# A change to a kernel

A Trainium2 kernel in Tile for eight cores. Each change is traced through the code before it is run; then its result is given, and at the end why.

## The inputs

From the reference program:

~~~python
kernel_name = 'mk_seq_postln_d1_jaxref_r4_bf6818'
~~~

The reference program's inputs, by name, type and shape, before any split over the cores:

~~~text
L0_attn_x: bfloat16 [4, 2048, 256]
L0_attn_Wqkv: bfloat16 [768, 256]
L0_attn_bqkv: bfloat16 [768]
L0_attn_Wpre: bfloat16 [16, 16]
L0_attn_Wpost: bfloat16 [16, 16]
L0_attn_Wout: bfloat16 [256, 256]
L0_attn_bout: bfloat16 [256]
L0_ffn_ln_gamma: bfloat16 [256]
L0_ffn_ln_beta: bfloat16 [256]
L0_ffn_mu: bfloat16 [256, 16, 16]
L0_ffn_scale: bfloat16 [1]
L0_ffn_w1: bfloat16 [16, 256, 64]
L0_ffn_b1: bfloat16 [16, 64]
L0_ffn_w2: bfloat16 [16, 64, 256]
L0_ffn_b2: bfloat16 [16, 256]
~~~

## The kernel

This version passes the check below. Parts that the changes do not touch are left out, as marked.

~~~python
import contextlib
import ml_dtypes
import numpy as np
import concourse.bass as bass
from concourse import mybir
from concourse.kernels.custom_comms.operand import get_peer_info
from concourse.libnrt import ArmIdentity
BF = mybir.dt.bfloat16
F32 = mybir.dt.float32
ACT = mybir.ActivationFunctionType
ALU = mybir.AluOpType
AX = mybir.AxisListType.X
POOL = mybir.EngineType.Pool
N = 2048
C = 256
OWN = 1024
NBLK = 8
NHB = 16
NSTEP = 128
LAG = 2
Z_LO, Z_HI, S_MAX2 = 1e-25, 1e30, 900.0
QK_SCALE = 0.25
LN_EPS = 1e-5
BATCH = ("core_a", "core_b")
def input_shard_spec():
    return {"L0_attn_x": (BATCH, None, None)}
def _peer(arm, rank):
    me = arm.logical
    to = next(
        k for k in (ArmIdentity(i, n=128) for i in range(128)) if k.logical == me - me % 8 + rank
    )
    return get_peer_info(arm.pa, to.pa)
def kernel(tc, ins, outs):
    nc = tc.nc
    nc_allow = nc.allow_low_precision(reason="bf16 operands")
    with nc_allow, nc.allow_non_contiguous_dma(reason="small weight layouts"):
        _body(tc, ins, outs)
def _body(tc, ins, outs):
    nc = tc.nc
    V, S, G, T = nc.vector, nc.scalar, nc.gpsimd, nc.tensor
# ... lines 41 to 46 left out
    fr = np.arange(N, dtype=np.float32)[None, :] * inv[:, None]
    cos_d = nc.inline_tensor(np.tile(np.cos(fr), (16, 1)).astype(bf), name="cos_t")
    sin_d = nc.inline_tensor(np.tile(np.sin(fr), (16, 1)).astype(bf), name="sin_t")
# ... lines 50 to 56 left out
    gath = [nc.dram_tensor(f"gath{b}", [8, 128, C], BF) for b in range(NBLK)]
    st = contextlib.ExitStack()
    with st:
        cp = st.enter_context(tc.sbuf_pool(name="const", bufs=1))
        keep = st.enter_context(tc.sbuf_pool(name="keep", bufs=1))
        xs = keep.tile([128, 16, C], BF, name="xs")
        xv = x[0, :, :]
        cs = cp.tile([128, 392], BF, name="cs")
        wq = cp.tile([128, 6, C], BF, name="wq")
        brow = cp.tile([1, 1024], BF, name="brow")
        wpp = cp.tile([16, 32], BF, name="wpp")
        cos_s = keep.tile([128, N], BF, name="cos_s")
        sin_s = keep.tile([128, N], BF, name="sin_s")
# ... lines 70 to 72 left out
        for k, (base, o) in enumerate(((own, 0), (own, 512), (oth, 0), (oth, 512))):
# ... lines 74 to 78 left out
            if k == 0:
                nc.sync.dma_start(out=cos_s[:, 0:OWN], in_=cos_d[:, bass.ds(own, OWN)])
                nc.scalar.dma_start(out=sin_s[:, 0:OWN], in_=sin_d[:, bass.ds(own, OWN)])
        nc.sync.dma_start(out=cos_s[:, OWN:N], in_=cos_d[:, bass.ds(oth, OWN)])
        nc.scalar.dma_start(out=sin_s[:, OWN:N], in_=sin_d[:, bass.ds(oth, OWN)])
        G.dma_start(out=brow[:, 0:768], in_=ins["L0_attn_bqkv"][:].unsqueeze(0))
        G.dma_start(out=wpp[:, 0:16], in_=ins["L0_attn_Wpre"][:, :].rearrange("g h -> h g"))
        G.dma_start(out=wpp[:, 16:32], in_=ins["L0_attn_Wpost"][:, :].rearrange("g h -> h g"))
        G.dma_start(out=brow[:, 768:1024], in_=ins["L0_attn_bout"][:].unsqueeze(0))
        ident = cs[:, 0:128]
        mask8 = cs[:, 128:136]
        e16 = cs[0:16, 136:264]
        e8 = cs[0:8, 264:392]
        wo = cp.tile([128, 2, C], BF, name="wo")
        nc.sync.dma_start(out=wo[:], in_=ins["L0_attn_Wout"][:, :].rearrange("(t p) c -> p t c", p=128))
        vecs = cp.tile([128, 2, C], BF, name="vecs")
        for i, nm in enumerate(["L0_ffn_ln_gamma", "L0_ffn_ln_beta"]):
            G.dma_start(out=vecs[:, i, :], in_=ins[nm][:].partition_broadcast(128))
        gam_b, bet_b = (vecs[:, i, :] for i in range(2))
        scl = cp.tile([128, 1], BF, name="scl")
        G.dma_start(out=scl[:], in_=ins["L0_ffn_scale"][:].partition_broadcast(128))
        mu = cp.tile([128, 2, C], BF, name="mu")
        G.dma_start(out=mu[:], in_=ins["L0_ffn_mu"][:, :, :].rearrange("(c p) e s -> p c (e s)", p=128))
        w1 = cp.tile([128, 2, 16, 64], BF, name="w1")
        for c in range(2):
            G.dma_start(
                out=w1[:, c], in_=ins["L0_ffn_w1"][:, c * 128 : (c + 1) * 128, :].rearrange("e p h -> p e h")
            )
        w2 = cp.tile([128, 8, C], BF, name="w2")
# ... lines 108 to 110 left out
        b1r = cp.tile([8, 128], BF, name="b1r")
        G.dma_start(out=b1r[:], in_=ins["L0_ffn_b1"][:, :].rearrange("(k e) h -> k (e h)", e=2))
        b2r = cp.tile([8, 2, C], BF, name="b2r")
        G.dma_start(out=b2r[:], in_=ins["L0_ffn_b2"][:, :].rearrange("(c e) d -> e c d", c=2))
        kT = keep.tile([128, 2, N], BF, name="kT")
        qT = keep.tile([128, 2, OWN], BF, name="qT")
        vv = keep.tile([128, 16, C], BF, name="vv")
        xT = keep.tile([128, 2, N], BF, name="xT")
        x1a = xT[:].rearrange("p c n -> p (c n)").bitcast(F32).rearrange("p (b c) -> p b c", c=C)
        xn1 = keep.tile([128, NBLK, C + 1], BF, name="xn1")
        dsp = cos_s[:].rearrange("p (b c) -> p b c", c=C)
        cmb = sin_s[:].rearrange("p (b e n) -> p b e n", e=2, n=128)
        zc = keep.tile([128, NBLK], F32, name="zc")
        wT = cp.tile([128, 2, 2, 2, 16, 8], BF, name="wT")
        wvT = cp.tile([128, 2, C], BF, name="wvT")
        wpb = cp.tile([128, 32], BF, name="wpb")
        bqk = cp.tile([128, 4], F32, name="bqk")
        brp = cp.tile([1, 2, 2, 16, 8], BF, name="brp")
        wblk = cp.tile([128, 16, 8], BF, name="wblk")
        muu = cp.tile([128, 2, C], BF, name="muu")
        woT = cp.tile([128, 2, C], BF, name="woT")
        b1T = cp.tile([128, 8], F32, name="b1T")
        b2x = cp.tile([128, 2, C], F32, name="b2x")
        sclf = cp.tile([128, 2], F32, name="sclf")
        mhalf = cp.tile([128, 2], F32, name="mhalf")
        epsc = cp.tile([128, 1], F32, name="epsc")
        ones1 = cp.tile([1, 128], BF, name="ones1")
        onesf = cp.tile([128, 1], F32, name="onesf")
        part = keep.tile([128, 2, C + 2], F32, name="part")
        hbd = keep.tile([128, 8, 32], BF, name="hbd")
        zall = keep.tile([128, NSTEP], F32, name="zall")
        V.memset(ones1[:], 1.0)
        V.memset(mhalf[:], -0.5)
        V.memset(epsc[:], LN_EPS)
        V.memset(onesf[:], 1.0)
        G.memset(xn1[:, :, C : C + 1], 1.0)
        G.memset(part[:, :, C + 1 : C + 2], 0.0)
        G.memset(hbd[:], 0.0)
        qp = st.enter_context(tc.sbuf_pool(name="qp", bufs=2))
        pp = st.enter_context(tc.sbuf_pool(name="pp", bufs=4))
        ap_ = st.enter_context(tc.sbuf_pool(name="ap", bufs=2))
        ep = st.enter_context(tc.sbuf_pool(name="ep", bufs=2))
        psL = st.enter_context(tc.psum_pool(name="psL", bufs=2))
        psA = st.enter_context(tc.psum_pool(name="psA", bufs=2))
        psO = st.enter_context(tc.psum_pool(name="psO", bufs=1))
        psM = st.enter_context(tc.psum_pool(name="psM", bufs=1))
        def w_tr(t):
            ps = psA.tile([128, 2, 128], BF, name="pa")
            for c in range(2):
                T.transpose(ps[:, c, :], wq[:, t, c * 128 : (c + 1) * 128], ident)
            if t < 4:
                s_, hh = t // 2, (t % 2) * 8
                for c in range(2):
                    (V.tensor_copy if c == 0 else S.copy)(
                        wT[:, c, s_, :, hh : hh + 8, :],
                        ps[:, c, :].rearrange("p (h t d) -> p t h d", h=8, t=2),
                    )
            else:
                S.copy(wvT[:, :, (t - 4) * 128 : (t - 3) * 128], ps[:])
        def x_tr(tg):
            ps = psA.tile([128, 2, 2, 128], BF, name="pa")
            for c in range(2):
                for t in range(2):
                    T.transpose(ps[:, c, t, :], xs[:, tg * 2 + t, c * 128 : (c + 1) * 128], ident)
            (V.tensor_copy if tg % 2 == 0 else S.copy)(
                xT[:, :, tg * 256 : (tg + 1) * 256], ps[:].rearrange("p c t n -> p c (t n)")
            )
        def proj(s_, ch, dst, E, lo=0, hi=512, rk=None):
            if rk is None:
                rk = ep.tile([128, 2, 512], BF, name="rk", bufs=2)
                ps = psL.tile([128, 2, 512], F32, name="lg")
                for t in range(2):
                    for c in range(2):
                        T.matmul(
                            ps[:, t],
                            lhsT=wT[:, c, s_, t].rearrange("p h d -> p (h d)"),
                            rhs=xT[:, c, ch * 512 : (ch + 1) * 512],
                            start=c == 0,
                            stop=c == 1,
                        )
                    S.activation(rk[:, t, :], ps[:, t], ACT.Identity, bias=bqk[:, s_ * 2 + t : s_ * 2 + t + 1])
            n = hi - lo
            sl = slice(ch * 512 + lo, ch * 512 + hi)
            ta = ep.tile([128, 2, 512], BF, name="ta", bufs=2)
            tb = ep.tile([128, 2, 512], BF, name="tb", bufs=2)
            E.tensor_tensor(
                out=ta[:, :, 0:n],
                in0=rk[:, :, lo:hi],
                in1=cos_s[:, sl].unsqueeze(1).to_broadcast([128, 2, n]),
                op=ALU.mult,
            )
            for t in range(2):
                E.tensor_tensor(out=tb[:, t, 0:n], in0=rk[:, 1 - t, lo:hi], in1=sin_s[:, sl], op=ALU.mult)
            E.tensor_tensor(out=dst[:, 0, sl], in0=ta[:, 0, 0:n], in1=tb[:, 0, 0:n], op=ALU.subtract)
            E.tensor_tensor(out=dst[:, 1, sl], in0=ta[:, 1, 0:n], in1=tb[:, 1, 0:n], op=ALU.add)
            return rk
        qm, Pt, Wz, at, oacc, osb = {}, {}, {}, {}, {}, {}
        def qmix(qt, qsl, E, s0=0, s1=16):
            for c in range(2):
                E.tensor_tensor(
                    out=qt[:, c, s0:s1],
                    in0=qsl[:, c, s0 * 8 : s1 * 8]
                    .rearrange("p (s i) -> p s i", i=8)
                    .unsqueeze(2)
                    .to_broadcast([128, s1 - s0, 16, 8]),
                    in1=wpb[:, 0:16].unsqueeze(1).unsqueeze(3).to_broadcast([128, s1 - s0, 16, 8]),
                    op=ALU.mult,
                )
        def make_qmix(blk):
            qm[blk] = qp.tile([128, 2, 16, 16, 8], BF, name="qmix")
            qmix(qm[blk], qT[:, :, blk * 128 : (blk + 1) * 128], G)
        for t in (0, 1):
            w_tr(t)
        for s_ in range(2):
# ... lines 225 to 227 left out
        ps = psM.tile([128, 512], F32, name="pm")
        T.matmul(ps[:, 0:32], lhsT=e16, rhs=wpp[:], start=True, stop=True)
        for s_ in range(2):
# ... lines 231 to 244 left out
        qm[0] = qp.tile([128, 2, 16, 16, 8], BF, name="qmix")
        qmix(qm[0], qT[:, :, 0:128], V, 0, 4)
        for t in (2, 3):
            w_tr(t)
        proj(1, 0, kT, V)
        for ch in (1, 2, 3):
            x_tr(2 * ch)
            x_tr(2 * ch + 1)
            proj(1, ch, kT, V if ch < 3 else G)
        V.tensor_tensor(
            out=wblk[:],
            in0=wpb[:, 16:32].unsqueeze(2).to_broadcast([128, 16, 8]),
            in1=mask8.unsqueeze(1).to_broadcast([128, 16, 8]),
            op=ALU.mult,
        )
        for s0 in (4, 8, 12):
            qmix(qm[0], qT[:, :, 0:128], G, s0, s0 + 4)
        w_tr(4)
        w_tr(5)
        def v_proj(j2):
            ps = psM.tile([128, 2, C], F32, name="pm")
            for j in range(2):
                jc = j2 * 2 + j
                for c in range(2):
                    T.matmul(
                        ps[:, j],
                        lhsT=xT[:, c, jc * 128 : (jc + 1) * 128],
                        rhs=wvT[:, c, :],
                        start=c == 0,
                        stop=False,
                    )
                T.matmul(ps[:, j], lhsT=ones1[:], rhs=brow[:, 512:768], start=False, stop=True)
            V.tensor_copy(vv[:, j2 * 2 : j2 * 2 + 2, :], ps[:])
        def prep_wout():
            for o in range(2):
                ps = psM.tile([128, 2, 128], BF, name="pm")
                for c in range(2):
                    T.transpose(ps[:, c, :], wo[:, o, c * 128 : (c + 1) * 128], ident)
                V.tensor_copy(woT[:, :, o * 128 : (o + 1) * 128], ps[:])
        def prep_mu():
            V.tensor_copy(sclf[:, 0:1], scl[:])
            V.tensor_tensor(out=sclf[:, 1:2], in0=sclf[:, 0:1], in1=sclf[:, 0:1], op=ALU.mult)
            ps = psM.tile([128, 2, 2, 128], BF, name="pm")
            for e in range(2):
                for c in range(2):
                    T.transpose(ps[:, e, c, :], mu[:, c, e * 128 : (e + 1) * 128], ident)
            muT = ep.tile([128, 2, C], F32, name="ta", bufs=2)
            V.tensor_copy(muT[:], ps[:].rearrange("p e c d -> p e (c d)"))
            nr = ep.tile([128, 4], F32, name="nr", bufs=1)
            sq = ep.tile([128, C], F32, name="sq", bufs=1)
            for e in range(2):
                S.activation(sq[:], muT[:, e], ACT.Square, accum_out=nr[:, e : e + 1])
            V.tensor_scalar(out=nr[:, 0:2], in0=nr[:, 0:2], scalar1=1e-24, scalar2=None, op0=ALU.max)
            G.tensor_tensor(out=nr[:, 2:4], in0=nr[:, 0:2], in1=mhalf[:], op=ALU.pow)
            mub = ep.tile([128, 2, C], BF, name="mub", bufs=1)
            for e in range(2):
                V.tensor_scalar(
                    out=mub[:, e], in0=muT[:, e], scalar1=nr[:, 2 + e : 3 + e], scalar2=None, op0=ALU.mult
                )
            ps = psM.tile([128, 2, 2, 128], BF, name="pm")
            for c in range(2):
                for e in range(2):
                    T.transpose(ps[:, c, e, :], mub[:, e, c * 128 : (c + 1) * 128], ident)
            V.tensor_copy(muu[:], ps[:].rearrange("p c e n -> p c (e n)"))
        def prep_ffn():
            ps = psM.tile([128, 2, C], F32, name="pm")
            for c in range(2):
                T.matmul(ps[:, c, :], lhsT=e8, rhs=b2r[:, c, :], start=True, stop=True)
            V.tensor_copy(b2x[:], ps[:])
            ps = psM.tile([128, 128], BF, name="pm")
            T.transpose(ps[:, 0:8], b1r[:], ident[0:8, 0:8])
            V.tensor_copy(b1T[:], ps[:, 0:8])
        lt = {}
        def z_to_w(z):
            rz = pp.tile([128, 1], F32, name="rz")
            V.reciprocal(rz[:], z)
            wz = pp.tile([128, 128], BF, name="wz")
            V.tensor_scalar(
                out=wz[:], in0=wblk[:].rearrange("p g i -> p (g i)"), scalar1=rz[:], scalar2=None, op0=ALU.mult
            )
            return wz
        def qk_mm(dst, qt, s, q):
            for c in range(2):
                T.matmul(
                    dst,
                    lhsT=qt[:, c, s].rearrange("p g i -> p (g i)"),
                    rhs=kT[:, c, q * 512 : (q + 1) * 512],
                    start=c == 0,
                    stop=c == 1,
                )
        def qk(n, q):
            blk, s = n // 16, n % 16
            if q == 0:
                Pt[n] = pp.tile([128, N], BF, name="P")
                Wz[n] = pp.tile([128, 2], F32, name="zz")
            if q % 2 == 0:
                lt[0] = psL.tile([128, 1024], F32, name="lg")
            o = (q % 2) * 512
            qk_mm(lt[0][:, o : o + 512], qm[blk], s, q)
            if q % 2 == 1:
                h = q // 2
                S.activation(
                    Pt[n][:, h * 1024 : (h + 1) * 1024],
                    lt[0][:],
                    ACT.Exp,
                    scale=QK_SCALE,
                    accum_out=Wz[n][:, h : h + 1],
                )
            if q == 3:
                zz = Wz[n]
                V.tensor_tensor(out=zall[:, n : n + 1], in0=zz[:, 0:1], in1=zz[:, 1:2], op=ALU.add)
                Wz[n] = z_to_w(zall[:, n : n + 1])
        def post_mm(P, wz, a, s, jq):
            pa = psA.tile([128, 512], F32, name="pa")
            for jl in range(4):
                jc = jq * 4 + jl
                T.matmul(
                    pa[:, jl * 128 : (jl + 1) * 128],
                    lhsT=P[:, jc * 128 : (jc + 1) * 128],
                    rhs=wz[:],
                    start=True,
                    stop=True,
                )
            V.tensor_copy(
                a[:, jq * 4 : (jq + 1) * 4, :, s * 8 : (s + 1) * 8],
                pa[:].rearrange("p (j g i) -> p j g i", j=4, g=16),
            )
        def post(m, jq):
            hb, s = m // 8, m % 8
            if s == 0 and jq == 0:
                at[hb] = ap_.tile([128, 16, 16, 64], BF, name="at")
            post_mm(Pt[m], Wz[m], at[hb], s, jq)
        def av_mm(oa, a, gp, jq):
            for jl in range(4):
                jc = jq * 4 + jl
                T.matmul(
                    oa[:, gp].rearrange("p a d -> p (a d)"),
                    lhsT=a[:, jc, 2 * gp : 2 * gp + 2, :].rearrange("p a i -> p (a i)"),
                    rhs=vv[:, jc, gp * 32 : (gp + 1) * 32],
                    start=jc == 0,
                    stop=jc == 15,
                )
        def av_out(oa, ob, b2):
            for a in range(2):
                S.copy(ob[b2 * 64 : (b2 + 1) * 64, :, a, :], oa[a * 64 : (a + 1) * 64, :, a, :])
        def av(hb, gp, jq):
            if gp == 0 and jq == 0:
                oacc[hb] = psO.tile([128, 8, 2, 16], F32, name="oacc")
            av_mm(oacc[hb], at[hb], gp, jq)
            if gp == 7 and jq == 3:
                blk, b2 = hb // 2, hb % 2
                if b2 == 0:
                    osb[blk] = ep.tile([128, 8, 2, 16], BF, name="osb")
                av_out(oacc[hb], osb[blk], b2)
        def epilogue(osb_, bsl, fb=None):
            def at_blk(t):
                return t[:, bsl, :].rearrange("p o c -> p (o c)")
            ob = osb_[:].rearrange("p g a d -> p (g a d)")
            pt = psM.tile([128, 2, 128], BF, name="pm")
            for c in range(2):
                T.transpose(pt[:, c, :], ob[:, c * 128 : (c + 1) * 128], ident)
            oT = ep.tile([128, 2, 128], BF, name="oT")
            S.copy(oT[:], pt[:])
            py = psM.tile([128, C], F32, name="pm")
            T.matmul(py[:], lhsT=ones1[:], rhs=brow[:, 768:1024], start=True, stop=False)
            for c in range(2):
                T.matmul(py[:], lhsT=oT[:, c, :], rhs=woT[:, c, :], start=False, stop=c == 1)
            r = ep.tile([128, C], F32, name="r")
            V.tensor_tensor(out=r[:], in0=py[:], in1=at_blk(xs), op=ALU.add)
            mv = ep.tile([128, 16], F32, name="mv")
            V.bn_stats(mv[:, 0:6], r[:])
            V.bn_aggr(mv[:, 6:8], mv[:, 0:6])
            mean, var = mv[:, 6:7], mv[:, 7:8]
            V.tensor_scalar(out=mv[:, 8:9], in0=var, scalar1=1.0 + LN_EPS, scalar2=LN_EPS * LN_EPS, op0=ALU.mult, op1=ALU.add)
            V.tensor_scalar(out=mv[:, 9:10], in0=var, scalar1=LN_EPS, scalar2=None, op0=ALU.add)
            G.tensor_tensor(out=mv[:, 10:12], in0=mv[:, 8:10], in1=mhalf[:], op=ALU.pow)
            t = ep.tile([128, C], F32, name="t")
            V.scalar_tensor_tensor(out=t[:], in0=r[:], scalar=mean, in1=gam_b, op0=ALU.subtract, op1=ALU.mult)
            xn = xn1[:, bsl, 0:C].rearrange("p o c -> p (o c)")
            V.scalar_tensor_tensor(out=xn, in0=t[:], scalar=mv[:, 10:11], in1=bet_b, op0=ALU.mult, op1=ALU.add)
            pu = psM.tile([128, 2, 128], BF, name="pm")
            for c in range(2):
                T.transpose(pu[:, c, :], xn[:, c * 128 : (c + 1) * 128], ident)
            xuT = ep.tile([128, 2, 128], BF, name="xuT")
            V.tensor_copy(xuT[:], pu[:])
            jk = ep.tile([128, C], F32, name="jk", bufs=1)
            S.activation(jk[:], xn, ACT.Square, accum_out=mv[:, 12:13])
            V.tensor_scalar(out=mv[:, 13:14], in0=mv[:, 12:13], scalar1=1e-24, scalar2=None, op0=ALU.max)
            G.tensor_tensor(out=mv[:, 14:15], in0=mv[:, 13:14], in1=mhalf[:, 0:1], op=ALU.pow)
            V.tensor_tensor(out=mv[:, 15:16], in0=mv[:, 14:15], in1=sclf[:, 0:1], op=ALU.mult)
            pl = psM.tile([128, C], F32, name="pm")
            for c in range(2):
                T.matmul(pl[:], lhsT=xuT[:, c, :], rhs=muu[:, c, :], start=c == 0, stop=c == 1)
            zcb = zc[:, bsl]
            if fb is None:
                ex = at_blk(dsp)
                S.activation(ex, pl[:], ACT.Exp, scale=mv[:, 15:16], accum_out=zcb)
            else:
                identf, lgT, nsl = fb
                lgn = ep.tile([128, C], F32, name="t")
                V.tensor_scalar(out=lgn[:], in0=pl[:], scalar1=mv[:, 15:16], scalar2=None, op0=ALU.mult)
                mx = ep.tile([128, 2], F32, name="mx")
                V.tensor_reduce(out=mx[:, 0:1], in_=lgn[:], axis=AX, op=ALU.max)
                V.tensor_scalar(out=mx[:, 1:2], in0=mx[:, 0:1], scalar1=-1.0, scalar2=None, op0=ALU.mult)
                exf = ep.tile([128, C], BF, name="exf")
                S.activation(exf[:], lgn[:], ACT.Exp, bias=mx[:, 1:2], accum_out=zcb)
                ex = exf[:]
                pt = psM.tile([128, 2, 128], F32, name="pm")
# ... lines 453 to 455 left out
            pc = psM.tile([128, 2, 128], BF, name="pm")
# ... lines 457 to 459 left out
            V.tensor_scalar(
                out=at_blk(x1a), in0=r[:], scalar1=mean, scalar2=mv[:, 11:12], op0=ALU.subtract, op1=ALU.mult
            )
        for n in range(NSTEP + LAG):
            if n < NSTEP and n % 16 == 4 and n // 16 + 1 < NBLK:
                make_qmix(n // 16 + 1)
            m = n - LAG
            for q in range(4):
                if n < NSTEP:
                    qk(n, q)
                if m >= 0:
                    post(m, q)
                if m >= 8:
                    av(m // 8 - 1, m % 8, q)
            if n < 8:
                v_proj(n)
            if n == 1:
                proj(0, 0, qT, V, 128, 512, rk0)
            if n == 12:
                prep_wout()
            if n == 14:
                prep_mu()
            if n == 28:
                prep_ffn()
            if n == 10:
                proj(0, 1, qT, V)
            if m >= 16 and m % 16 == 7:
                epilogue(osb[m // 16 - 1], bass.ds(m // 16 - 1, 1))
        for gp in range(8):
            for q in range(4):
                av(NHB - 1, gp, q)
        fl = ep.tile([128, NSTEP + 4], F32, name="fl", bufs=1)
        V.tensor_scalar(out=fl[:, 0:NSTEP], in0=zall[:], scalar1=Z_LO, scalar2=None, op0=ALU.is_ge)
        V.scalar_tensor_tensor(
            out=fl[:, 0:NSTEP], in0=zall[:], scalar=Z_HI, in1=fl[:, 0:NSTEP], op0=ALU.is_le, op1=ALU.mult
        )
        V.tensor_scalar(out=fl[:, NSTEP : NSTEP + 1], in0=sclf[:, 1:2], scalar1=S_MAX2, scalar2=None, op0=ALU.is_le)
        V.tensor_reduce(out=fl[:, NSTEP + 1 : NSTEP + 2], in_=fl[:, 0 : NSTEP + 1], axis=AX, op=ALU.add)
        pf = psA.tile([128, 512], F32, name="pa")
        T.matmul(pf[0:1, 0:1], lhsT=fl[:, NSTEP + 1 : NSTEP + 2], rhs=onesf[:], start=True, stop=True)
        flag = ep.tile([1, 1], mybir.dt.int32, name="flag", bufs=1)
        V.tensor_scalar(
            out=flag[:], in0=pf[0:1, 0:1], scalar1=128.0 * (NSTEP + 1) - 0.5, scalar2=None, op0=ALU.is_lt
        )
        fv = nc.values_load(flag[0:1, 0:1], min_val=0, max_val=1)
        epilogue(osb[NBLK - 1], bass.ds(NBLK - 1, 1))
        def slots():
            for e in range(2):
                ps = psL.tile([128, 1024], F32, name="lg")
                for b in range(NBLK):
                    T.matmul(
                        ps[:, 0 : C + 1],
                        lhsT=dsp[:, b, e * 128 : (e + 1) * 128],
                        rhs=xn1[:, b, :],
                        start=b == 0,
                        stop=b == NBLK - 1,
                    )
                (V.tensor_copy if e == 0 else S.copy)(part[:, e, 0 : C + 1], ps[:, 0 : C + 1])
        slots()
        def fallback():
            identf = ep.tile([128, 128], F32, name="identf", bufs=1)
            V.tensor_copy(identf[:], ident)
            lgT = ap_.tile([128, 2, OWN], F32, name="at")
            a = ap_.tile([128, 16, 16, 64], BF, name="at")
            with tc.For_i(0, NBLK, 1) as blk:
                qt = qp.tile([128, 2, 16, 16, 8], BF, name="qmix")
                qmix(qt, qT[:, :, bass.ds(blk * 128, 128)], G)
                ob = ep.tile([128, 8, 2, 16], BF, name="osb")
                for s in range(16):
                    lgs = [psL.tile([128, 1024], F32, name="lg") for _ in range(2)]
                    mz = pp.tile([128, 8], F32, name="mz")
# ... lines 531 to 536 left out
                    P = pp.tile([128, N], BF, name="P")
# ... lines 538 to 550 left out
                    if s % 8 == 7:
                        oa = psO.tile([128, 8, 2, 16], F32, name="oacc")
# ... lines 553 to 557 left out
            mcol = ep.tile([128, 2], F32, name="mx")
            V.tensor_reduce(out=part[:, :, C + 1], in_=lgT[:], axis=AX, op=ALU.max)
            V.tensor_scalar(out=mcol[:], in0=part[:, :, C + 1], scalar1=-1.0, scalar2=None, op0=ALU.mult)
            et = pp.tile([128, 2, OWN], BF, name="P")
            for e in range(2):
                S.activation(et[:, e], lgT[:, e], ACT.Exp, bias=mcol[:, e : e + 1])
            for b in range(NBLK):
                pt = psM.tile([128, 2, 128], BF, name="pm")
# ... lines 566 to 571 left out
        peer = keep.tile([128, 2, C + 2], F32, name="peer")
        ob = xs[:, 8:16, :]
        outf = out[:, :, :].rearrange("b n c -> (b n) c")
        with tc.collective(
            replica_groups=[list(range(8))], shared_outs=[peer[:]] + [g[:, :, :] for g in gath], sems=1 + NBLK
        ) as cc:
# ... lines 578 to 589 left out
            mg = ep.tile([128, 8, 2], F32, name="mg", bufs=1)
# ... lines 591 to 600 left out
            si = ep.tile([128, 2, C], BF, name="si", bufs=1)
# ... lines 602 to 613 left out
            siT = ep.tile([128, 2, C], BF, name="siT", bufs=1)
            pt = psA.tile([128, 2, 2, 128], BF, name="pa")
# ... lines 616 to 619 left out
            ph = psM.tile([128, 8, 64], F32, name="pm")
# ... lines 621 to 629 left out
            hs = ep.tile([128, 8, 32], F32, name="hs", bufs=1)
# ... lines 631 to 639 left out
            so = ep.tile([128, 2, C], BF, name="so", bufs=1)
            for e in range(2):
                ps = psA.tile([128, 512], F32, name="pa")
                for k in range(4):
# ... lines 644 to 650 left out
                    )
                V.tensor_tensor(out=so[:, e, :], in0=ps[:, 0:C], in1=b2x[:, e, :], op=ALU.add)
            rzc = ep.tile([128, NBLK], F32, name="rzc", bufs=1)
            V.reciprocal(rzc[:], zc[:])
            for b2 in range(NBLK // 2):
                w = ep.tile([128, 2, 8], F32, name="fw", bufs=2)
                w2_ = ep.tile([128, 3, 2], F32, name="fw2", bufs=2)
                rr = ep.tile([128, 2, C], F32, name="ta", bufs=2)
                for i in range(2):
                    b = b2 * 2 + i
                    pool, nm = (psL, "lg") if i else (psA, "pa")
                    ps = pool.tile([128, 512], F32, name=nm)
                    for e in range(2):
                        T.matmul(ps[:, 0:C], lhsT=cmb[:, b, e, :], rhs=so[:, e, :], start=e == 0, stop=e == 1)
                    V.scalar_tensor_tensor(
                        out=rr[:, i], in0=ps[:, 0:C], scalar=rzc[:, b : b + 1], in1=x1a[:, b, :], op0=ALU.mult, op1=ALU.add
                    )
                    V.bn_stats(w[:, i, 0:6], rr[:, i])
                    V.bn_aggr(w[:, i, 6:8], w[:, i, 0:6])
                S.activation(w2_[:, 0], w[:, :, 7], ACT.Sqrt, bias=epsc[:])
                V.reciprocal(w2_[:, 1], w2_[:, 0])
                V.scalar_tensor_tensor(
                    out=w2_[:, 2], in0=w[:, :, 6], scalar=-1.0, in1=w2_[:, 1], op0=ALU.mult, op1=ALU.mult
                )
                for i in range(2):
                    b = b2 * 2 + i
                    S.activation(
                        ob[:, b, :],
                        rr[:, i],
                        ACT.Identity,
                        scale=w2_[:, 1, i : i + 1],
                        bias=w2_[:, 2, i : i + 1],
                    )
            for b4 in range(2):
                nc.sync.dma_start(
                    out=outf[b4 * 512 : (b4 + 1) * 512, :].rearrange("(t p) c -> p t c", p=128),
                    in_=ob[:, b4 * 4 : (b4 + 1) * 4, :],
                )
            for arm in tc.SwitchCoreId([POOL], n=128):
                me = arm.logical % 8
                if me != 0:
                    pi = _peer(arm, 0)
                    for b in range(NBLK):
                        cc.remote_dma(
                            gath[b][me, :, :],
                            ob[:, b, :],
                            remote_sem=sem_g[b],
                            pid=pi.peer_pid,
# ... lines 699 to 710 left out
~~~

## The check

Each version is built for the chip and then run in the instruction-level simulator with its race detector on. The run must end, and the outputs must be finite and agree with the reference within bounds. A version can fail by a data race, a semaphore race, a deadlock, NaN or inf, wrong values, a read of memory that it has not written, or a refusal by the build. The simulator fills memory that was never written with NaN and refuses most reads of bytes that still belong to an earlier tile. Tile gives a tile its slot at its first write; tiles of one tag take their slots in the order in which the code first writes them, while other ready work may be reordered; a deadlock over slots is found when the kernel is built.

## Change 1, to the kernel above

~~~diff
--- before.py
+++ after.py
@@ -84,6 +84,8 @@
         G.dma_start(out=brow[:, 0:768], in_=ins["L0_attn_bqkv"][:].unsqueeze(0))
         G.dma_start(out=wpp[:, 0:16], in_=ins["L0_attn_Wpre"][:, :].rearrange("g h -> h g"))
         G.dma_start(out=wpp[:, 16:32], in_=ins["L0_attn_Wpost"][:, :].rearrange("g h -> h g"))
+        scl = cp.tile([128, 1], BF, name="scl")
+        G.dma_start(out=scl[:], in_=ins["L0_ffn_scale"][:].partition_broadcast(128))
         G.dma_start(out=brow[:, 768:1024], in_=ins["L0_attn_bout"][:].unsqueeze(0))
         ident = cs[:, 0:128]
         mask8 = cs[:, 128:136]
@@ -95,8 +97,6 @@
         for i, nm in enumerate(["L0_ffn_ln_gamma", "L0_ffn_ln_beta"]):
             G.dma_start(out=vecs[:, i, :], in_=ins[nm][:].partition_broadcast(128))
         gam_b, bet_b = (vecs[:, i, :] for i in range(2))
-        scl = cp.tile([128, 1], BF, name="scl")
-        G.dma_start(out=scl[:], in_=ins["L0_ffn_scale"][:].partition_broadcast(128))
         mu = cp.tile([128, 2, C], BF, name="mu")
         G.dma_start(out=mu[:], in_=ins["L0_ffn_mu"][:, :, :].rearrange("(c p) e s -> p c (e s)", p=128))
         w1 = cp.tile([128, 2, 16, 64], BF, name="w1")
@@ -131,7 +131,7 @@
         woT = cp.tile([128, 2, C], BF, name="woT")
         b1T = cp.tile([128, 8], F32, name="b1T")
         b2x = cp.tile([128, 2, C], F32, name="b2x")
-        sclf = cp.tile([128, 2], F32, name="sclf")
+        gamf = cp.tile([128, C], F32, name="gamf")
         mhalf = cp.tile([128, 2], F32, name="mhalf")
         epsc = cp.tile([128, 1], F32, name="epsc")
         ones1 = cp.tile([1, 128], BF, name="ones1")
@@ -142,6 +142,8 @@
         V.memset(ones1[:], 1.0)
         V.memset(mhalf[:], -0.5)
         V.memset(epsc[:], LN_EPS)
+        cgam = cp.tile([128, 1], F32, name="cgam")
+        V.memset(cgam[:], (1.0 + LN_EPS) ** -0.5)
         V.memset(onesf[:], 1.0)
         G.memset(xn1[:, :, C : C + 1], 1.0)
         G.memset(part[:, :, C + 1 : C + 2], 0.0)
@@ -155,7 +157,8 @@
         psO = st.enter_context(tc.psum_pool(name="psO", bufs=1))
         psM = st.enter_context(tc.psum_pool(name="psM", bufs=1))
         def w_tr(t):
-            ps = psA.tile([128, 2, 128], BF, name="pa")
+            pool, nm = (psM, "pm") if t % 2 else (psO, "oacc")
+            ps = pool.tile([128, 2, 128], BF, name=nm)
             for c in range(2):
                 T.transpose(ps[:, c, :], wq[:, t, c * 128 : (c + 1) * 128], ident)
             if t < 4:
@@ -168,32 +171,32 @@
             else:
                 S.copy(wvT[:, :, (t - 4) * 128 : (t - 3) * 128], ps[:])
         def x_tr(tg):
-            ps = psA.tile([128, 2, 2, 128], BF, name="pa")
+            ps = psL.tile([128, 2, 2, 128], BF, name="lg")
             for c in range(2):
                 for t in range(2):
                     T.transpose(ps[:, c, t, :], xs[:, tg * 2 + t, c * 128 : (c + 1) * 128], ident)
-            (V.tensor_copy if tg % 2 == 0 else S.copy)(
+            (V.tensor_copy if tg == 0 else S.copy)(
                 xT[:, :, tg * 256 : (tg + 1) * 256], ps[:].rearrange("p c t n -> p c (t n)")
             )
         def proj(s_, ch, dst, E, lo=0, hi=512, rk=None):
             if rk is None:
                 rk = ep.tile([128, 2, 512], BF, name="rk", bufs=2)
-                ps = psL.tile([128, 2, 512], F32, name="lg")
                 for t in range(2):
+                    ps = psA.tile([128, 512], F32, name="pa")
                     for c in range(2):
                         T.matmul(
-                            ps[:, t],
+                            ps[:],
                             lhsT=wT[:, c, s_, t].rearrange("p h d -> p (h d)"),
                             rhs=xT[:, c, ch * 512 : (ch + 1) * 512],
                             start=c == 0,
                             stop=c == 1,
                         )
-                    S.activation(rk[:, t, :], ps[:, t], ACT.Identity, bias=bqk[:, s_ * 2 + t : s_ * 2 + t + 1])
+                    S.activation(rk[:, t, :], ps[:], ACT.Identity, bias=bqk[:, s_ * 2 + t : s_ * 2 + t + 1])
             n = hi - lo
             sl = slice(ch * 512 + lo, ch * 512 + hi)
             ta = ep.tile([128, 2, 512], BF, name="ta", bufs=2)
             tb = ep.tile([128, 2, 512], BF, name="tb", bufs=2)
-            E.tensor_tensor(
+            V.tensor_tensor(
                 out=ta[:, :, 0:n],
                 in0=rk[:, :, lo:hi],
                 in1=cos_s[:, sl].unsqueeze(1).to_broadcast([128, 2, n]),
@@ -201,8 +204,8 @@
             )
             for t in range(2):
                 E.tensor_tensor(out=tb[:, t, 0:n], in0=rk[:, 1 - t, lo:hi], in1=sin_s[:, sl], op=ALU.mult)
-            E.tensor_tensor(out=dst[:, 0, sl], in0=ta[:, 0, 0:n], in1=tb[:, 0, 0:n], op=ALU.subtract)
-            E.tensor_tensor(out=dst[:, 1, sl], in0=ta[:, 1, 0:n], in1=tb[:, 1, 0:n], op=ALU.add)
+            V.tensor_tensor(out=dst[:, 0, sl], in0=ta[:, 0, 0:n], in1=tb[:, 0, 0:n], op=ALU.subtract)
+            V.tensor_tensor(out=dst[:, 1, sl], in0=ta[:, 1, 0:n], in1=tb[:, 1, 0:n], op=ALU.add)
             return rk
         qm, Pt, Wz, at, oacc, osb = {}, {}, {}, {}, {}, {}
         def qmix(qt, qsl, E, s0=0, s1=16):
@@ -250,7 +253,7 @@
         for ch in (1, 2, 3):
             x_tr(2 * ch)
             x_tr(2 * ch + 1)
-            proj(1, ch, kT, V if ch < 3 else G)
+            proj(1, ch, kT, V if ch == 2 else G)
         V.tensor_tensor(
             out=wblk[:],
             in0=wpb[:, 16:32].unsqueeze(2).to_broadcast([128, 16, 8]),
@@ -281,9 +284,8 @@
                 for c in range(2):
                     T.transpose(ps[:, c, :], wo[:, o, c * 128 : (c + 1) * 128], ident)
                 V.tensor_copy(woT[:, :, o * 128 : (o + 1) * 128], ps[:])
+        mun = {}
         def prep_mu():
-            V.tensor_copy(sclf[:, 0:1], scl[:])
-            V.tensor_tensor(out=sclf[:, 1:2], in0=sclf[:, 0:1], in1=sclf[:, 0:1], op=ALU.mult)
             ps = psM.tile([128, 2, 2, 128], BF, name="pm")
             for e in range(2):
                 for c in range(2):
@@ -295,7 +297,12 @@
             for e in range(2):
                 S.activation(sq[:], muT[:, e], ACT.Square, accum_out=nr[:, e : e + 1])
             V.tensor_scalar(out=nr[:, 0:2], in0=nr[:, 0:2], scalar1=1e-24, scalar2=None, op0=ALU.max)
-            G.tensor_tensor(out=nr[:, 2:4], in0=nr[:, 0:2], in1=mhalf[:], op=ALU.pow)
+            G.tensor_tensor(out=nr[:, 0:2], in0=nr[:, 0:2], in1=mhalf[:], op=ALU.pow)
+            G.tensor_tensor(out=nr[:, 2:4], in0=nr[:, 0:2], in1=scl[:].to_broadcast([128, 2]), op=ALU.mult)
+            G.tensor_tensor(out=gamf[:], in0=gam_b, in1=cgam[:].to_broadcast([128, C]), op=ALU.mult)
+            mun[0] = (muT, nr)
+        def prep_mu2():
+            muT, nr = mun[0]
             mub = ep.tile([128, 2, C], BF, name="mub", bufs=1)
             for e in range(2):
                 V.tensor_scalar(
@@ -323,8 +330,8 @@
                 out=wz[:], in0=wblk[:].rearrange("p g i -> p (g i)"), scalar1=rz[:], scalar2=None, op0=ALU.mult
             )
             return wz
-        def qk_mm(dst, qt, s, q):
-            for c in range(2):
+        def qk_mm(dst, qt, s, q, cs_=(0, 1)):
+            for c in cs_:
                 T.matmul(
                     dst,
                     lhsT=qt[:, c, s].rearrange("p g i -> p (g i)"),
@@ -332,15 +339,18 @@
                     start=c == 0,
                     stop=c == 1,
                 )
-        def qk(n, q):
+        def qk(n, q, c):
             blk, s = n // 16, n % 16
-            if q == 0:
-                Pt[n] = pp.tile([128, N], BF, name="P")
-                Wz[n] = pp.tile([128, 2], F32, name="zz")
-            if q % 2 == 0:
-                lt[0] = psL.tile([128, 1024], F32, name="lg")
+            if c == 0:
+                if q == 0:
+                    Pt[n] = pp.tile([128, N], BF, name="P")
+                    Wz[n] = pp.tile([128, 2], F32, name="zz")
+                if q % 2 == 0:
+                    lt[0] = psL.tile([128, 1024], F32, name="lg")
             o = (q % 2) * 512
-            qk_mm(lt[0][:, o : o + 512], qm[blk], s, q)
+            qk_mm(lt[0][:, o : o + 512], qm[blk], s, q, (c,))
+            if c == 0:
+                return
             if q % 2 == 1:
                 h = q // 2
                 S.activation(
@@ -354,9 +364,11 @@
                 zz = Wz[n]
                 V.tensor_tensor(out=zall[:, n : n + 1], in0=zz[:, 0:1], in1=zz[:, 1:2], op=ALU.add)
                 Wz[n] = z_to_w(zall[:, n : n + 1])
-        def post_mm(P, wz, a, s, jq):
-            pa = psA.tile([128, 512], F32, name="pa")
-            for jl in range(4):
+        def post_mm(P, wz, a, s, jq, jls=(0, 1, 2, 3)):
+            for jl in jls:
+                if jl == 0:
+                    lt[1] = psA.tile([128, 512], F32, name="pa")
+                pa = lt[1]
                 jc = jq * 4 + jl
                 T.matmul(
                     pa[:, jl * 128 : (jl + 1) * 128],
@@ -365,17 +377,18 @@
                     start=True,
                     stop=True,
                 )
-            V.tensor_copy(
-                a[:, jq * 4 : (jq + 1) * 4, :, s * 8 : (s + 1) * 8],
-                pa[:].rearrange("p (j g i) -> p j g i", j=4, g=16),
-            )
-        def post(m, jq):
+                if jl == 3:
+                    V.tensor_copy(
+                        a[:, jq * 4 : (jq + 1) * 4, :, s * 8 : (s + 1) * 8],
+                        pa[:].rearrange("p (j g i) -> p j g i", j=4, g=16),
+                    )
+        def post(m, jq, jl):
             hb, s = m // 8, m % 8
-            if s == 0 and jq == 0:
+            if s == 0 and jq == 0 and jl == 0:
                 at[hb] = ap_.tile([128, 16, 16, 64], BF, name="at")
-            post_mm(Pt[m], Wz[m], at[hb], s, jq)
-        def av_mm(oa, a, gp, jq):
-            for jl in range(4):
+            post_mm(Pt[m], Wz[m], at[hb], s, jq, (jl,))
+        def av_mm(oa, a, gp, jq, jls=(0, 1, 2, 3)):
+            for jl in jls:
                 jc = jq * 4 + jl
                 T.matmul(
                     oa[:, gp].rearrange("p a d -> p (a d)"),
@@ -387,11 +400,11 @@
         def av_out(oa, ob, b2):
             for a in range(2):
                 S.copy(ob[b2 * 64 : (b2 + 1) * 64, :, a, :], oa[a * 64 : (a + 1) * 64, :, a, :])
-        def av(hb, gp, jq):
-            if gp == 0 and jq == 0:
+        def av(hb, gp, jq, jl):
+            if gp == 0 and jq == 0 and jl == 0:
                 oacc[hb] = psO.tile([128, 8, 2, 16], F32, name="oacc")
-            av_mm(oacc[hb], at[hb], gp, jq)
-            if gp == 7 and jq == 3:
+            av_mm(oacc[hb], at[hb], gp, jq, (jl,))
+            if gp == 7 and jq == 3 and jl == 3:
                 blk, b2 = hb // 2, hb % 2
                 if b2 == 0:
                     osb[blk] = ep.tile([128, 8, 2, 16], BF, name="osb")
@@ -415,11 +428,11 @@
             V.bn_stats(mv[:, 0:6], r[:])
             V.bn_aggr(mv[:, 6:8], mv[:, 0:6])
             mean, var = mv[:, 6:7], mv[:, 7:8]
-            V.tensor_scalar(out=mv[:, 8:9], in0=var, scalar1=1.0 + LN_EPS, scalar2=LN_EPS * LN_EPS, op0=ALU.mult, op1=ALU.add)
-            V.tensor_scalar(out=mv[:, 9:10], in0=var, scalar1=LN_EPS, scalar2=None, op0=ALU.add)
-            G.tensor_tensor(out=mv[:, 10:12], in0=mv[:, 8:10], in1=mhalf[:], op=ALU.pow)
+            for k, e in ((10, LN_EPS * LN_EPS / (1.0 + LN_EPS)), (11, LN_EPS)):
+                V.tensor_scalar(out=mv[:, k : k + 1], in0=var, scalar1=e, scalar2=None, op0=ALU.add)
+                G.tensor_tensor(out=mv[:, k : k + 1], in0=mv[:, k : k + 1], in1=mhalf[:, 0:1], op=ALU.pow)
             t = ep.tile([128, C], F32, name="t")
-            V.scalar_tensor_tensor(out=t[:], in0=r[:], scalar=mean, in1=gam_b, op0=ALU.subtract, op1=ALU.mult)
+            V.scalar_tensor_tensor(out=t[:], in0=r[:], scalar=mean, in1=gamf[:], op0=ALU.subtract, op1=ALU.mult)
             xn = xn1[:, bsl, 0:C].rearrange("p o c -> p (o c)")
             V.scalar_tensor_tensor(out=xn, in0=t[:], scalar=mv[:, 10:11], in1=bet_b, op0=ALU.mult, op1=ALU.add)
             pu = psM.tile([128, 2, 128], BF, name="pm")
@@ -430,8 +443,7 @@
             jk = ep.tile([128, C], F32, name="jk", bufs=1)
             S.activation(jk[:], xn, ACT.Square, accum_out=mv[:, 12:13])
             V.tensor_scalar(out=mv[:, 13:14], in0=mv[:, 12:13], scalar1=1e-24, scalar2=None, op0=ALU.max)
-            G.tensor_tensor(out=mv[:, 14:15], in0=mv[:, 13:14], in1=mhalf[:, 0:1], op=ALU.pow)
-            V.tensor_tensor(out=mv[:, 15:16], in0=mv[:, 14:15], in1=sclf[:, 0:1], op=ALU.mult)
+            G.tensor_tensor(out=mv[:, 15:16], in0=mv[:, 13:14], in1=mhalf[:, 0:1], op=ALU.pow)
             pl = psM.tile([128, C], F32, name="pm")
             for c in range(2):
                 T.matmul(pl[:], lhsT=xuT[:, c, :], rhs=muu[:, c, :], start=c == 0, stop=c == 1)
@@ -465,35 +477,45 @@
                 make_qmix(n // 16 + 1)
             m = n - LAG
             for q in range(4):
-                if n < NSTEP:
-                    qk(n, q)
-                if m >= 0:
-                    post(m, q)
-                if m >= 8:
-                    av(m // 8 - 1, m % 8, q)
+                for k in range(6):
+                    if k < 2 and n < NSTEP:
+                        qk(n, q, k)
+                    if k >= 2 and m >= 0:
+                        post(m, q, k - 2)
+                    if k < 4 and m >= 8:
+                        av(m // 8 - 1, m % 8, q, k)
+                if m == NSTEP - 1 and q > 0:
+                    for gp in range(8):
+                        for jl in range(4):
+                            av(NHB - 1, gp, q - 1, jl)
             if n < 8:
                 v_proj(n)
             if n == 1:
                 proj(0, 0, qT, V, 128, 512, rk0)
             if n == 12:
                 prep_wout()
+            if n == 10:
+                prep_mu()
             if n == 14:
-                prep_mu()
+                prep_mu2()
             if n == 28:
                 prep_ffn()
-            if n == 10:
+            if n == 11:
                 proj(0, 1, qT, V)
             if m >= 16 and m % 16 == 7:
                 epilogue(osb[m // 16 - 1], bass.ds(m // 16 - 1, 1))
         for gp in range(8):
-            for q in range(4):
-                av(NHB - 1, gp, q)
+            for jl in range(4):
+                av(NHB - 1, gp, 3, jl)
         fl = ep.tile([128, NSTEP + 4], F32, name="fl", bufs=1)
         V.tensor_scalar(out=fl[:, 0:NSTEP], in0=zall[:], scalar1=Z_LO, scalar2=None, op0=ALU.is_ge)
         V.scalar_tensor_tensor(
             out=fl[:, 0:NSTEP], in0=zall[:], scalar=Z_HI, in1=fl[:, 0:NSTEP], op0=ALU.is_le, op1=ALU.mult
         )
-        V.tensor_scalar(out=fl[:, NSTEP : NSTEP + 1], in0=sclf[:, 1:2], scalar1=S_MAX2, scalar2=None, op0=ALU.is_le)
+        V.tensor_tensor(out=fl[:, NSTEP + 2 : NSTEP + 3], in0=scl[:], in1=scl[:], op=ALU.mult)
+        V.tensor_scalar(
+            out=fl[:, NSTEP : NSTEP + 1], in0=fl[:, NSTEP + 2 : NSTEP + 3], scalar1=S_MAX2, scalar2=None, op0=ALU.is_le
+        )
         V.tensor_reduce(out=fl[:, NSTEP + 1 : NSTEP + 2], in_=fl[:, 0 : NSTEP + 1], axis=AX, op=ALU.add)
         pf = psA.tile([128, 512], F32, name="pa")
         T.matmul(pf[0:1, 0:1], lhsT=fl[:, NSTEP + 1 : NSTEP + 2], rhs=onesf[:], start=True, stop=True)
@@ -652,40 +674,29 @@
                 V.tensor_tensor(out=so[:, e, :], in0=ps[:, 0:C], in1=b2x[:, e, :], op=ALU.add)
             rzc = ep.tile([128, NBLK], F32, name="rzc", bufs=1)
             V.reciprocal(rzc[:], zc[:])
-            for b2 in range(NBLK // 2):
-                w = ep.tile([128, 2, 8], F32, name="fw", bufs=2)
-                w2_ = ep.tile([128, 3, 2], F32, name="fw2", bufs=2)
-                rr = ep.tile([128, 2, C], F32, name="ta", bufs=2)
-                for i in range(2):
-                    b = b2 * 2 + i
-                    pool, nm = (psL, "lg") if i else (psA, "pa")
-                    ps = pool.tile([128, 512], F32, name=nm)
-                    for e in range(2):
-                        T.matmul(ps[:, 0:C], lhsT=cmb[:, b, e, :], rhs=so[:, e, :], start=e == 0, stop=e == 1)
-                    V.scalar_tensor_tensor(
-                        out=rr[:, i], in0=ps[:, 0:C], scalar=rzc[:, b : b + 1], in1=x1a[:, b, :], op0=ALU.mult, op1=ALU.add
+            for b in range(NBLK):
+                w = ep.tile([128, 12], F32, name="fw", bufs=3)
+                rr = ep.tile([128, C], F32, name="fr", bufs=3)
+                pool, nm = (psL, "lg") if b % 2 else (psA, "pa")
+                ps = pool.tile([128, 512], F32, name=nm)
+                for e in range(2):
+                    T.matmul(ps[:, 0:C], lhsT=cmb[:, b, e, :], rhs=so[:, e, :], start=e == 0, stop=e == 1)
+                V.scalar_tensor_tensor(
+                    out=rr[:], in0=ps[:, 0:C], scalar=rzc[:, b : b + 1], in1=x1a[:, b, :], op0=ALU.mult, op1=ALU.add
+                )
+                V.bn_stats(w[:, 0:6], rr[:])
+                V.bn_aggr(w[:, 6:8], w[:, 0:6])
+                S.activation(w[:, 8:9], w[:, 7:8], ACT.Sqrt, bias=epsc[:])
+                V.reciprocal(w[:, 9:10], w[:, 8:9])
+                V.scalar_tensor_tensor(
+                    out=w[:, 10:11], in0=w[:, 6:7], scalar=-1.0, in1=w[:, 9:10], op0=ALU.mult, op1=ALU.mult
+                )
+                S.activation(ob[:, b, :], rr[:], ACT.Identity, scale=w[:, 9:10], bias=w[:, 10:11])
+                if b % 2 == 1:
+                    nc.sync.dma_start(
+                        out=outf[(b - 1) * 128 : (b + 1) * 128, :].rearrange("(t p) c -> p t c", p=128),
+                        in_=ob[:, b - 1 : b + 1, :],
                     )
-                    V.bn_stats(w[:, i, 0:6], rr[:, i])
-                    V.bn_aggr(w[:, i, 6:8], w[:, i, 0:6])
-                S.activation(w2_[:, 0], w[:, :, 7], ACT.Sqrt, bias=epsc[:])
-                V.reciprocal(w2_[:, 1], w2_[:, 0])
-                V.scalar_tensor_tensor(
-                    out=w2_[:, 2], in0=w[:, :, 6], scalar=-1.0, in1=w2_[:, 1], op0=ALU.mult, op1=ALU.mult
-                )
-                for i in range(2):
-                    b = b2 * 2 + i
-                    S.activation(
-                        ob[:, b, :],
-                        rr[:, i],
-                        ACT.Identity,
-                        scale=w2_[:, 1, i : i + 1],
-                        bias=w2_[:, 2, i : i + 1],
-                    )
-            for b4 in range(2):
-                nc.sync.dma_start(
-                    out=outf[b4 * 512 : (b4 + 1) * 512, :].rearrange("(t p) c -> p t c", p=128),
-                    in_=ob[:, b4 * 4 : (b4 + 1) * 4, :],
-                )
             for arm in tc.SwitchCoreId([POOL], n=128):
                 me = arm.logical % 8
                 if me != 0:
~~~

### Trace

1. Hunks in order.
   - `scl` and its load move earlier.
   - `sclf` becomes `gamf` [128,256] F32; `cgam` is added.
   - `w_tr` moves to tags `oacc`/`pm`, `x_tr` to `lg`, `proj` to two `pa` tiles. Parts of rope move to V.
   - `prep_mu` is split (n=10 and n=14), with `scl` folded into `nr[:, 2:4]`.
   - `qk_mm`, `post_mm` and `av_mm` are issued one matmul at a time, with `lt[1]` carrying the `pa` tile.
   - The epilogue gets a new rsqrt form in `mv[:, 10]` and `mv[:, 11]`.
   - The main loop interleaves six k slots, and hb=15's `av` runs partly at m=127.
   - The flag squares `scl` into `fl[:, 130]`.
   - The tail goes per block with `fw` [128,12] and a new tag `fr` [128,256] F32, both `bufs=3`, plus four output DMAs.

2. PSUM tags. `lg` is 1024 F32 = 4 KiB = 2 banks, times 2 = 4. `pa` takes 2, `oacc` 1, `pm` 1, total 8. The `w_tr` tile is 512 B, the `x_tr` tile 1 KiB, and the `proj` tile one bank. Nothing grows.

3. Algebra of the epilogue. The old value was (var(1+e)+e²)^-½, which equals (1+e)^-½ · (var+e²/(1+e))^-½. The second factor is `mv[:, 10]`. The first is in `gamf`, written by G at n=10, before the first epilogue at m=23. Column 11 keeps (var+e)^-½. Columns 8, 9 and 14 are no longer read in printed lines. `mv[:, 15]` is now only the norm, while `nr[:, 2:4]` brings `scl` into `mub` and so into `muu`. Values close.

4. `muT` lives from n=10 to n=14 in tag `ta` (2 slots). Does an intermediate `ta` need its slot? Only `proj(0, 1, qT, V)` at n=11 allocates one, and it takes the other slot. `prep_mu2` then reads `muT`, with no third request between. Closed.

5. `fl` has 132 columns; column 130 is written by `V.tensor_tensor(out=fl[:, NSTEP + 2 : NSTEP + 3]` before it is compared. The reduction reads 0:129, so it gets no unwritten column. Closed.

6. Split `qk` and `post`. For q=0, c=0 starts and c=1 stops in one bank of `lg`; q=1 uses the other bank. The `av` matmul between them targets `oacc`. `post` opens `pa` at jl=0 and copies at jl=3, each matmul being start and stop. Since `v_proj` and `proj` do not touch `lt`, the handle holds. Closed.

7. hb=15 at n=129, m=127. At q=1 the regular call is `av(14, 7, 1, k)`, then `av(15, 0, 0, 0)` requests `oacc`, `bufs=1`, while `oacc[14]` still awaits q=2, q=3 and `av_out`. Is it a cycle? The later `av(14, 7, ...)` matmuls need only `at[14]` and `oacc[14]`, so they can be scheduled ahead of the blocked writes. No cycle appears.

8. Same loop, accumulation. At q=1, gp=0 issues jc=0..3 with `start=jc == 0`, then gp=1 issues its own start, through gp=7. All eight gp lie in one 1 KiB area of one bank and the same quadrants. The Trainium skill's PSUM page states that a starting matmul clears written bits over the whole 2 KiB bank on those quadrants. At q=2, gp=0 jc=4 has `start=False` and finds its bit cleared, so it overwrites and loses jc 0..3. That holds for gp 0..6; gp=7 survives. In the old loop gp finished all four jq before the next start. So 64 rows of block 7 would lose a quarter of the keys in 14 of 16 heads. On a chip this is a finite wrong value, if the kernel builds.

9. Space. The tight aliasing (`x1a` in `xT`, `dsp` in `cos_s`) raises the question whether `fr` and `gamf` fit. Bytes per partition, padded to 32:
   - `keep`: `xs`, `kT`, `vv`, `xT` 32768; `cos_s`, `sin_s`, `qT` 12288; `xn1` 4128; `zc` 32; `part` 2080; `peer` 2080; `hbd` 512; `zall` 512. Total 54400.
   - `const`: `cs` 800, `wq` 3072, `brow` 2048, `w1` 4096, `w2` 4096, `wT` 2048, `b2x` 2048. 1024 each for `wo`, `vecs`, `mu`, `b2r`, `wvT`, `brp`, `muu`, `woT`, `gamf` = 9216. `b1r`, `wblk`, `ones1` 768; `wpp`, `wpb` 128; `scl`, `bqk`, `b1T`, `mhalf`, `epsc`, `onesf`, `cgam` 224. Total 28544.
   - `qp`: 2 × 8192 = 16384.
   - `pp`: 4 × (4096 + 256 + 32 + 32 + 32) = 17792.
   - `ap`: 2 × 32768 = 65536.
   - `ep`: `rk`, `ta`, `tb` 12288; `nr` 32; `sq`, `mub`, `jk` 3072; `osb`, `oT`, `xuT`, `exf` 4096; `r`, `t` 4096; `mv` 128; `mx` 64; `fl` 544; `flag` 32; `identf` 512; `mg` 64; `si`, `siT`, `hs`, `so` 4096; `rzc` 32; `fw` 192; `fr` 3072. Total 32320.

   The sum is 54400+28544+16384+17792+65536+32320 = 214976.

10. The limit. The Trainium skill's SBUF page gives 224 KiB active less 16 KiB descriptor scratch, about 208 KiB = 212992. The new total is 1984 over. The old one drops `fr` 3072, `gamf` 1024, `cgam` 32 and `fw` 192, and adds `sclf` 32, old `fw` 128 and `fw2` 64. That is 210880, which is 2112 under, consistent with the passing kernel. Left-out lines could only add tiles. The page says "about", so the exact edge carries some doubt.

11. New tail otherwise. Block b uses `w` columns 0..10, each written before its read. `ob[:, b - 1 : b + 1, :]` is sent after both writes. No further fault there.

12. Epilogue and fallback are partly left out; their defaults `jls=(0, 1, 2, 3)` and `cs_=(0, 1)` keep the old call forms.

13. Weighing. Two faults stand. The space overrun is met at build, before any simulation. The interleaved starts in `oacc` would give wrong values on a chip if the space did fit. The forecast is a refusal for space.

Verdict before the run: the build refuses it (chance of passing: 7 in 100).

### Result

The version was refused by the build.

~~~text
ValueError: Not enough space for pool "ep" with 31.5625 kb per partition, max_allocated=0 in MemoryType.SB. There was 29.46875 kb per partition left
Pool allocated at kernel.py:174
~~~

## Trying a fix

Step 9 found it: its `ep` total of 32320 bytes is the message's 31.5625 kb, against 29.46875 kb left. The repair must free 2144 bytes; `fr` (3072) can use idle `ta` and `tb` slots. Step 8's interleaved starts in `oacc` need finished groups.

~~~diff
--- before.py
+++ after.py
@@ -485,8 +485,4 @@
                     if k < 4 and m >= 8:
                         av(m // 8 - 1, m % 8, q, k)
-                if m == NSTEP - 1 and q > 0:
-                    for gp in range(8):
-                        for jl in range(4):
-                            av(NHB - 1, gp, q - 1, jl)
             if n < 8:
                 v_proj(n)
@@ -506,6 +502,7 @@
                 epilogue(osb[m // 16 - 1], bass.ds(m // 16 - 1, 1))
         for gp in range(8):
-            for jl in range(4):
-                av(NHB - 1, gp, 3, jl)
+            for q in range(4):
+                for jl in range(4):
+                    av(NHB - 1, gp, q, jl)
         fl = ep.tile([128, NSTEP + 4], F32, name="fl", bufs=1)
         V.tensor_scalar(out=fl[:, 0:NSTEP], in0=zall[:], scalar1=Z_LO, scalar2=None, op0=ALU.is_ge)
@@ -677,5 +674,5 @@
             for b in range(NBLK):
                 w = ep.tile([128, 12], F32, name="fw", bufs=3)
-                rr = ep.tile([128, C], F32, name="fr", bufs=3)
+                rr = ep.tile([128, C], F32, name="tb" if b % 2 else "ta", bufs=2)
                 pool, nm = (psL, "lg") if b % 2 else (psA, "pa")
                 ps = pool.tile([128, 512], F32, name=nm)
~~~

Without `fr`, `ep` takes 29248 bytes, 28.5625 kb, so 928 bytes stay free. The tail alternates over four slots of 2048 bytes, each large enough for `rr`. Each `gp` of the last half block now finishes its four `jq` before the next start clears the bank, and `oacc[14]` is read out before `oacc[15]` is requested. The remaining risk is an unseen slip in the split matmuls or the reordered setup, which looks small. Chance of passing: 88 in 100.

The patched version passed the check.

The run confirms that the pools now fit and that the outputs agree with the reference; the patched version was not run on a chip. The patch cures the shortage and keeps three or more `rr` buffers. It gives up the early `av` calls of the last half block. The new `av` order was not tested alone. "need finished groups" is too strong for a chip: by the PSUM page, one start for the whole bank, at `gp` 0 issued first, would also serve there.

## Why change 1 failed

The rule is the build's: every tag of an SBUF pool, if its tiles are placed without `offset=`, takes its size times `bufs`, and the pool must fit in what the pools entered earlier and still open leave.

`gamf` takes 1024 bytes more in `const`, and `cgam` only replaces `sclf`. Before the change `rr` reused `ta`, so `ep` took 29248 bytes against 31200 left, and 1952 were spare. `gamf` alone would have fitted; `fr` alone would not.

On a chip. The build refuses this version, so no program exists and nothing reaches a chip.

The trace in hindsight. Step 9 decided it, with step 10's limit.

False is step 10's "The new total is 1984 over": the message gives 32320 − 30176 = 2144. Its "2112 under" for the old kernel should accordingly be 1952. The 160 bytes between lie in the other pools or in the limit; step 10 itself allowed for left-out tiles and for the "about" in the page's 208 KiB.

Step 8's second fault is real by the code and the PSUM page, but no run showed it: the build stopped before it, and the patched version has each `gp` finish its four `jq` before the next start. The patched version also requests `oacc[15]` only after the last use of `oacc[14]`.

To carry over. When a tile in a nearly full SBUF pool gets a new tag, add up tag size times `bufs` against what the earlier pools leave, including growth in those pools. When matmul groups sharing a bank and quadrants are interleaved, check whether a later start falls between two matmuls of an open group.
